# A change to a kernel

A Trainium2 kernel in raw Bass. Each change is traced through the code before it is run; then its result is given, and at the end why.

## The inputs

The reference program's inputs, by name, type and shape:

~~~text
x: float32 [32, 64, 256]
ctx_512: float32 [32, 64, 64]
L0_attn_q_w: float32 [256, 256]
L0_attn_q_b: float32 [256]
L0_attn_k_w: float32 [256, 256]
L0_attn_k_b: float32 [256]
L0_attn_v_w: float32 [256, 256]
L0_attn_v_b: float32 [256]
L0_attn_o_w: float32 [256, 256]
L0_attn_o_b: float32 [256]
L0_xattn_q_norm_w: float32 [256]
L0_xattn_k_norm_w: float32 [64]
L0_xattn_w_out: float32 [256, 256]
L0_ffn_Wq: float32 [256, 256]
L0_ffn_Wk: float32 [256, 256]
L0_ffn_Wv: float32 [256, 256]
L0_ffn_Wo: float32 [256, 256]
L0_ffn_w_ln1: float32 [256]
L0_ffn_w_ln2: float32 [256]
L0_ffn_Wr: float32 [8, 256]
L0_ffn_Wg: float32 [8, 512, 256]
L0_ffn_Wu: float32 [8, 512, 256]
L0_ffn_Wd: float32 [8, 256, 512]
L1_attn_w_qkv: float32 [384, 256]
L1_attn_b_qkv: float32 [384]
L1_attn_w_out: float32 [256, 256]
L1_attn_b_out: float32 [256]
L1_xattn_Wq: float32 [2048, 256]
L1_xattn_w_kc_q: float32 [16, 128, 192]
L1_xattn_w_kc_kv: float32 [16, 128, 64]
L1_xattn_W_qr: float32 [16, 192, 64]
L1_xattn_W_kr: float32 [16, 64, 64]
L1_xattn_Wo: float32 [256, 2048]
L1_ffn_weight_up: float32 [1024, 256]
L1_ffn_weight_down: float32 [256, 1024]
L1_ffn_norm_weight: float32 [256]
L1_ffn_gamma: float32 [256]
~~~

## The kernel

This version passes the check below. Parts that the changes do not touch are left out, as marked.

~~~python
from collections import namedtuple
from contextlib import ExitStack
import numpy as np
import concourse.bass as bass
from concourse import mybir
ALU = mybir.AluOpType
ACT = mybir.ActivationFunctionType
AX = mybir.AxisListType
F32 = mybir.dt.float32
BF16 = mybir.dt.bfloat16
F32R = mybir.dt.float32r
U32 = mybir.dt.uint32
B, S, D = 32, 64, 256
DC = 64
P = 128
PAIRS = B // 2
TOK = B * S
KC = D // P
# ... lines 19 to 25 left out
ROUND = 1.5 * 2.0 ** 23
# ... lines 27 to 76 left out
    def __init__(self, sem, base=0):
        self.sem, self.base = sem, base
def pipelined(eng, groups, per, stages, margin=2):
    deepest = max(lag for _, lag in stages)
    first = min(groups, -(-(deepest + margin) // per))
    for unit in range(first * per):
        for stage, lag in stages:
            if unit >= lag:
                stage((unit - lag) // per, (unit - lag) % per)
    if first < groups:
        with eng.Fori(first, groups) as i:
            for u in range(per):
                for stage, lag in stages:
                    stage(i + (u - lag) // per, (u - lag) % per)
    for unit in range(groups * per, groups * per + deepest):
        for stage, lag in stages:
            if unit - lag < groups * per:
                stage((unit - lag) // per, (unit - lag) % per)
def wait_done(eng, sem, unit, times=1):
    eng.wait_ge(sem.sem, sem.base + (unit + 1) * times)
def wait_freed(eng, sem, unit, back, times=1):
    if isinstance(unit, int) and unit < back:
        return
    eng.wait_ge(sem.sem, sem.base + (unit + 1 - back) * times)
def least(value, limit):
    return min(value, limit) if isinstance(value, int) else value
def decoder(nc, dram, out):
    with ExitStack() as ctx:
        def sbuf(name, shape, dt=F32):
            return ctx.enter_context(nc.sbuf_tensor(name, shape, dt))
        def signals_of(prefix, names):
            return {n: Signal(ctx.enter_context(nc.semaphore(f"{prefix}_{n}"))) for n in names.split()}
# ... lines 109 to 134 left out
        T, SM = part(tables, TABLES), part(small, SMALL)
# ... lines 136 to 140 left out
        wk = part(work, [("xts", 512), ("qT", 512), ("kT", 512), ("kbd", 2048), ("vbd", 1024), ("sd", 2048),
                         ("pT", 1024), ("avT", 512), ("xn", 512), ("xo", 512), ("xe", 512)])
        xts = wk.xts.rearrange("p (b k t) -> p b k t", b=2, k=KC)
        qT = wk.qT.rearrange("p (b a t) -> p b a t", b=2, a=2)
        kT = wk.kT.rearrange("p (b a t) -> p b a t", b=2, a=2)
        kbd = wk.kbd.rearrange("p (b n) -> p b n", b=2)
        vbd = wk.vbd.rearrange("p (b n) -> p b n", b=2)
        sd = wk.sd.rearrange("p (b n) -> p b n", b=2)
        pT = wk.pT.rearrange("p (n t) -> p n t", n=8)
        avT = wk.avT.rearrange("p (b a t) -> p b a t", b=2, a=2)
        xn = wk.xn.rearrange("p (b c) -> p b c", b=2)
        xo = wk.xo.rearrange("p (b c) -> p b c", b=2)
        xe = wk.xe.rearrange("p (b k t) -> p b k t", b=2, k=KC)
        q_lat = nc.dram_tensor("latent_queries", (P, H1 // 2, TOK), F32, kind="Internal").ap()
        ld = sems("ld", "x0 xt0 early0 x xt ctx tables causal small early l1a latent ffn expert0 expert1")
        setup = sems("setup", "ones causal ident")
        stored = sems("out", "y")
        POST = "y stats aggr eps rstd xn x_stored ss ms rr xo xtr xe xt_stored"
        def stat_cols(slot, j, n=1):
            return stat[:, slot * 64 + j:slot * 64 + j + n]
        def dve_add_residual(L, i, slot, unit, pair, acc, out_ready, acc_times=1):
# ... lines 162 to 165 left out
            if L.rms:
                wait_freed(nc.vector, L.s.xo, unit, 2)
            nc.vector.tensor_tensor(xn[:, slot], acc, X[:, pair, :], ALU.add).then_inc(L.s.y.sem, 1)
        def dve_norm_stats(L, unit, slot):
# ... lines 170 to 175 left out
            nc.vector.tensor_scalar(stat_cols(slot, 10), stat_cols(slot, 9), LN_EPS, None, ALU.add).then_inc(L.s.eps.sem, 1)
        def pool_rstd(L, unit, slot):
            wait_done(nc.gpsimd, L.s.eps, unit)
            nc.gpsimd.tensor_tensor(stat_cols(slot, 11), stat_cols(slot, 10), T.negsq, ALU.pow).then_inc(L.s.rstd.sem, 1)
        def dve_norm(L, unit, slot):
            wait_done(nc.vector, L.s.rstd, unit)
            nc.vector.tensor_scalar(xn[:, slot], xn[:, slot], stat_cols(slot, 8), stat_cols(slot, 11),
                                    ALU.subtract, ALU.mult).then_inc(L.s.xn.sem, 1)
        def pool_store_x(L, unit, slot, pair):
            wait_done(nc.gpsimd, L.s.xn if L.norm else L.s.y, unit)
            if L.twice:
                nc.gpsimd.tensor_tensor(X[:, pair, :], X[:, pair, :], xn[:, slot], ALU.add).then_inc(L.s.x_stored.sem, 1)
            else:
                nc.gpsimd.tensor_copy(X[:, pair, :], xn[:, slot]).then_inc(L.s.x_stored.sem, 1)
        def act_square(L, unit, slot):
            wait_done(nc.scalar, L.s.xn if L.norm else L.s.y, unit)
            wait_freed(nc.scalar, L.s.xtr if L.transposes else L.s.xo, unit, 2)
            nc.scalar.activation(xo[:, slot], xn[:, slot], ACT.Square, accum_out=stat_cols(slot, 12)).then_inc(L.s.ss.sem, 1)
        def dve_mean_square(L, unit, slot):
            wait_done(nc.vector, L.s.ss, unit)
            nc.vector.tensor_scalar(stat_cols(slot, 13), stat_cols(slot, 12), 1.0 / D, L.rms, ALU.mult,
                                    ALU.add).then_inc(L.s.ms.sem, 1)
        def pool_rms(L, unit, slot):
            wait_done(nc.gpsimd, L.s.ms, unit)
            nc.gpsimd.tensor_tensor(stat_cols(slot, 14), stat_cols(slot, 13), T.negsq, ALU.pow).then_inc(L.s.rr.sem, 1)
        def dve_scale_rms(L, unit, slot):
            wait_done(nc.vector, L.s.rr, unit)
            nc.vector.tensor_scalar(xo[:, slot], xn[:, slot], stat_cols(slot, 14), None, ALU.mult).then_inc(L.s.xo.sem, 1)
        def pe_transpose_x(L, unit, slot):
            wait_done(nc.tensor, L.s.xo if L.rms else L.s.xn, unit)
            wait_freed(nc.tensor, L.s.xe, unit, 1)
# ... lines 207 to 210 left out
            src = xo if L.rms else xn
            for kc in range(KC):
                mm = nc.tensor.transpose(ps[:, 5, kc * P:(kc + 1) * P], src[:, slot, kc * P:(kc + 1) * P], T.ident)
            mm.then_inc(L.s.xtr.sem, 1)
        def act_copy_xt(L, unit, slot):
            wait_done(nc.scalar, L.s.xtr, unit)
            if L.router:
                wait_freed(nc.scalar, L.s.xt_stored, unit, 2)
                wait_freed(nc.scalar, L.s.routed, unit, 2)
            for kc in range(KC):
                scale = L.xt_scale[:, kc:kc + 1] if L.xt_scale is not None else 1.0
                dst = xe[:, slot, kc, :] if L.router else XT[:, kc, bass.ds(unit * P, P)]
                a = nc.scalar.activation(dst, ps[:, 5, kc * P:(kc + 1) * P], ACT.Copy, scale=scale)
            a.then_inc(L.s.xe.sem, 1)
        def pool_store_xt(L, unit, slot, pair):
            wait_done(nc.gpsimd, L.s.xe, unit)
            high = x_parts[:, 0, :, bass.ds(pair * P, P)]
            nc.gpsimd.tensor_copy(high, xe[:, slot]).then_inc(L.s.x_high.sem, 1)
            wait_done(nc.gpsimd, L.s.x_high, unit)
            nc.gpsimd.tensor_tensor(x_parts[:, 1, :, bass.ds(pair * P, P)], xe[:, slot], high.bitcast(F32),
                                    ALU.subtract).then_inc(L.s.xt_stored.sem, 1)
        def wait_sublayer(eng, L):
            eng.wait_ge(L.s.x_stored.sem, L.s.x_stored.base + PAIRS)
            if L.router:
                wait_done(eng, L.s.lg, PAIRS - 1)
            if L.transposes:
                wait_done(eng, L.s.xt_stored if L.router else L.s.xe, PAIRS - 1)
            elif L.rms:
                wait_done(eng, L.s.xo, PAIRS - 1)
        lin = named(bias_x=True, norm=True, rms=1e-5, transposes=False, router=False, xt_scale=None, twice=False,
                              s=sems("lin", POST + " ready xts q_psum kv_psum qb kb vb low ex qk kvz kvz_masked att "
                                     "den rden an atr anT o xb vones"))
        qk = wk.kbd[:, 0:1024].rearrange("p (b n) -> p b n", b=2)
        qk_exp = wk.pT.rearrange("p (b n) -> p b n", b=2)
        v_one = wk.sd[:, 0:544].rearrange("p (b h n) -> p b h n", b=2, h=2)
        kvz = wk.sd[:, 544:1632].rearrange("p (b q n) -> p b q n", b=2, q=4)
        an = wk.qT.rearrange("p (b n) -> p b n", b=2)
        lin_rec = scores_inv
        def lin_pool():
            s = lin.s
            pool = nc.gpsimd
            pool.memset(v_one[:, :, :, 128:136], 1.0).then_inc(s.vones.sem, 1)
            cross_keys_pool()
            pool.wait_ge(ld.xt0.sem, ld.xt0.base + 16)
            pool.wait_ge(ld.x0.sem, ld.x0.base + 16)
            pool.wait_ge(ld.small.sem, ld.small.base + 16)
            pool.wait_ge(ld.tables.sem, ld.tables.base + 16)
            def load(i, k):
                u = 2 * i + k
                if isinstance(u, int) and u == FIRST:
                    pool.wait_ge(ld.xt.sem, ld.xt.base + 16)
                    pool.wait_ge(ld.x.sem, ld.x.base + 16)
                wait_freed(pool, s.kv_psum, u, 2)
                pool.tensor_copy(xts[:, k], XT[:, :, bass.ds(u * P, P)]).then_inc(s.xts.sem, 1)
# ... lines 265 to 273 stand in the diff
            pe.wait_ge(ld.early0.sem, ld.early0.base + 16)
            pe.wait_ge(ld.tables.sem, ld.tables.base + 16)
            def project(i, k):
                u = 2 * i + k
                wait_done(pe, s.xts, u)
                wait_freed(pe, s.qb, u, 2)
                for m in range(2):
                    for kc in range(KC):
                        mm = pe.matmul(ps[:, 2 + k, m * P:(m + 1) * P], early.l0_q[:, kc * D + m * P:kc * D + (m + 1) * P],
                                       xts[:, k, kc], start=kc == 0, stop=kc == 1)
                mm.then_inc(s.q_psum.sem, 1)
                wait_freed(pe, s.kb, u, 2)
                wait_freed(pe, s.vb, u, 2)
                for kc in range(KC):
                    mm = pe.matmul(ps[:, k, :], xts[:, k, kc], early.l0_kv[:, kc * 512:(kc + 1) * 512],
                                   start=kc == 0, stop=kc == 1)
                mm.then_inc(s.kv_psum.sem, 1)
            def sums(i, k):
                u = 2 * i + k
                wait_done(pe, s.qk, u)
                wait_done(pe, s.vb, u)
                pe.wait_ge(s.vones.sem, s.vones.base + 1)
                wait_freed(pe, s.kvz_masked, u, 1)
                for b in range(2):
                    for h in range(2):
                        r = slice(64 * b, 64 * b + 64)
                        mm = pe.matmul(ps[:, 4 + b, h * 136:(h + 1) * 136], qk[r, k, 256 + h * P:256 + (h + 1) * P],
                                       v_one[r, k, h, :], start=True, stop=True)
                mm.then_inc(s.kvz.sem, 1)
            def attend(i, k):
                u = 2 * i + k
                wait_done(pe, s.kvz_masked, u)
                wait_freed(pe, s.an, u, 1)
                for b in range(2):
                    for h in range(2):
                        mm = pe.matmul(ps[64 * b:64 * b + 64, 6, h * 136:(h + 1) * 136],
                                       qk[:, k, h * P + 64 * b:h * P + 64 * b + 64], kvz[:, k, 2 * b + h, :],
                                       start=True, stop=True)
                mm.then_inc(s.att.sem, 1)
            def turn(i, k):
                u = 2 * i + k
                wait_done(pe, s.an, u)
                wait_freed(pe, s.y, u, 1)
                for h in range(2):
                    mm = pe.transpose(ps[:, 7, 256 + h * P:256 + (h + 1) * P], an[:, k, h * P:(h + 1) * P], T.ident)
                mm.then_inc(s.atr.sem, 1)
            def project_out(i, k):
                u = 2 * i + k
                wait_done(pe, s.anT, u)
                wait_freed(pe, s.y, u, 1)
# ... lines 324 to 330 stand in the diff
            act.wait_ge(ld.small.sem, ld.small.base + 16)
            act.wait_ge(ld.tables.sem, ld.tables.base + 16)
            act.activation(ident_bf[:, :], T.ident, ACT.Copy).then_inc(setup.ident.sem, 1)
            def bias_q(i, k):
                u = 2 * i + k
                wait_done(act, s.q_psum, u)
                wait_freed(act, s.att, u, 2)
                for m in range(2):
                    a = act.activation(qk[:, k, m * P:(m + 1) * P], ps[:, 2 + k, m * P:(m + 1) * P], ACT.Identity,
                                       bias=SM.l0_qb[:, m:m + 1])
                a.then_inc(s.qb.sem, 1)
            def exponent(i, k):
                u = 2 * i + k
                wait_done(act, s.low, u)
                act.activation(qk_exp[:, k], qk_exp[:, k], ACT.Exp).then_inc(s.ex.sem, 1)
            def copy_att(i, k):
                u = 2 * i + k
# ... lines 348 to 355 stand in the diff
            dve.wait_ge(ld.small.sem, ld.small.base + 16)
            dve.wait_ge(ld.tables.sem, ld.tables.base + 16)
            def bias_kv(i, k):
                u = 2 * i + k
                wait_done(dve, s.kv_psum, u)
                wait_freed(dve, s.kvz, u, 2)
                dve.tensor_tensor(qk[:, k, 256:512], ps[:, k, 0:256], SM.l0_kvb[:, 0:256], ALU.add).then_inc(s.kb.sem, 1)
                dve.tensor_tensor(v_one[:, k, :, 0:P], ps[:, k, 256:512].rearrange("p (h n) -> p h n", h=2),
                                  SM.l0_kvb[:, 256:512].rearrange("p (h n) -> p h n", h=2), ALU.add).then_inc(s.vb.sem, 1)
            def low(i, k):
                u = 2 * i + k
                wait_done(dve, s.qb, u)
                wait_done(dve, s.kb, u)
                wait_freed(dve, s.qk, u, 2)
                dve.tensor_scalar(qk_exp[:, k], qk[:, k], 0.0, None, ALU.min).then_inc(s.low.sem, 1)
            def elu(i, k):
                u = 2 * i + k
                wait_done(dve, s.ex, u)
                dve.scalar_tensor_tensor(out=qk[:, k], in0=qk[:, k], scalar=0.0, in1=qk_exp[:, k], op0=ALU.max,
                                         op1=ALU.add).then_inc(s.qk.sem, 1)
            def keep_heads(i, k):
                u = 2 * i + k
                wait_done(dve, s.kvz, u)
                wait_freed(dve, s.att, u, 2)
                mask = T.kvz_mask[:, None, :].broadcast_to([P, 2, 136])
                for b in range(2):
                    ins = dve.tensor_tensor(kvz[:, k, 2 * b:2 * b + 2, :], ps[:, 4 + b, 0:272].rearrange("p (h n) -> p h n", h=2),
                                            mask, ALU.mult)
                ins.then_inc(s.kvz_masked.sem, 1)
            def divide(i, k):
                u = 2 * i + k
                wait_done(dve, s.att, u)
                both = ps[:, 6, 0:272].rearrange("p (h n) -> p h n", h=2)
                den = scores_sum[:, k, :]
                dve.tensor_scalar(den.rearrange("p (h n) -> p h n", h=2), both[:, :, 128:136], 1e-6, None,
                                  ALU.add).then_inc(s.den.sem, 1)
                wait_done(dve, s.den, u)
                dve.reciprocal(lin_rec[:, k, :], den).then_inc(s.rden.sem, 1)
                wait_done(dve, s.rden, u)
                wait_freed(dve, s.atr, u, 2)
                for h in range(2):
                    rec = lin_rec[:, k, 8 * h:8 * h + 8, None].broadcast_to([P, 8, 16])
                    ins = dve.tensor_tensor(an[:, k, h * P:(h + 1) * P].rearrange("p (n e) -> p n e", n=8),
                                            both[:, h, 0:P].rearrange("p (n e) -> p n e", n=8), rec, ALU.mult)
                ins.then_inc(s.an.sem, 1)
            def post1(i, k):
                u = 2 * i + k
                dve_add_residual(lin, i, k, u, u, ps[:, 7, 0:D], s.o)
                dve_norm_stats(lin, u, k)
            def post3(i, k):
                u = 2 * i + k
                wait_freed(dve, lin.s.xo, u, 1)
                dve_mean_square(lin, u, k)
            def post4(i, k):
                u = 2 * i + k
                wait_done(dve, s.rr, u)
# ... lines 412 to 419 stand in the diff
        soft_sems = signals_of("soft", SOFT + " " + POST)
        counted = {n: 0 for n in (SOFT + " " + POST).split()}
        def soft(kind, drop, **k):
            signals = {}
            for n in counted:
                if n in drop.split():
                    continue
                signals[n] = Signal(soft_sems[n].sem, counted[n])
                times = k.get("upp", 1) if n in UNIT_STEPS else 1
                times *= {"rope": 3, "av": 2 if kind == "latent" else 1}.get(n, 1)
                counted[n] += 1 if n == "zero" else PAIRS * times
            if kind == "self0":
                signals["y"] = Signal(soft_sems["own_y"].sem)
            project = 1 if kind == "cross" else 0
            n = project + (1 if kind == "latent" else 2)
            turn_x = n + 5 if k.get("rms") else n + 4
            lags = named(project=project, scores=n, values_in=n + 1, turn=n + 2, out=n + 3, turn_x=turn_x, route=turn_x + 1)
            return named(**{**dict(lags=lags, kind=kind, upp=1, bias_x=False, norm=True, rms=None, transposes=True, router=False,
                                   xt_scale=None, v_ahead=3, masked=False, twice=False, s=named(**signals)), **k})
        QUANT = "xw amax gam inv_gam q1 q2 part down own_y"
        def only(names):
            return " ".join(n for n in counted if n not in names.split())
        cross = soft("cross", QUANT + " xt_stored x_high xts qk_psum v_psum xb avT1 routed lg", scale=0.25, rms=1e-5, xt_scale=SM.ln1, masked=True, v_ahead=None)
        causal_self = soft("self0", QUANT + " y rope qk_t xq kst xb avT1 stats aggr eps rstd xn", scale=0.25, norm=False, rms=1e-5,
                           xt_scale=SM.ln2, router=True, masked=True, twice=True)
        grouped = soft("self1", QUANT + " xt_stored x_high rope qk_t xq kst avT1 ss ms rr xo routed lg", scale=8.0 ** -0.5, bias_x=True, upp=2, v_ahead=1)
        latent = soft("latent", "x_high rope xq xts kbd qk_psum v_psum xb ss ms rr xo routed lg xtr xe xt_stored " + QUANT, scale=1.0,
                      v_ahead=None, transposes=False)
        ffn = soft("ffn", only("ss ms rr xw amax gam inv_gam q1 q2 xo xtr xe scored exped pt0 pt1 ptc0 ptc1 part down o y stats aggr "
                               "eps rstd xn x_stored"), transposes=False)
        qry = named(**signals_of("qry", "q mult add t out"), high=Signal(lin.s.ex.sem, PAIRS), low=Signal(lin.s.qk.sem, PAIRS),
                    sent=[Signal(ld.x0.sem, 16), Signal(ld.xt0.sem, 16)],
                    back=[Signal(ld.expert0.sem, 16 * E // 2), Signal(ld.expert1.sem, 16 * E // 2)])
        xq = wk.xts.rearrange("p (b n) -> p b n", b=2)
        kst = kT[:, :, 1, :]
        k_rope = mid[:, 0:1024].rearrange("p (t n) -> p t n", t=PAIRS)
        rope_w = mid[:, 1024:1536].rearrange("p (b n) -> p b n", b=2)
        k_tmp = mid[:, 1536:4608].rearrange("p (b t n) -> p b t n", b=3, t=PAIRS)
        qts = wk.kbd.rearrange("p (b h t) -> p b h t", b=2, h=8)
        fold_o = big[:, 4096:6144].rearrange("p (n c) -> p n c", n=8)
        cT = work[:, 0:1024].rearrange("p (n t) -> p n t", n=8)
        logits = sbuf("logits", [P, PAIRS, E])
        def at(L, i, k):
            return 2 * L.upp * i + k, k % 2, 2 * i + k // L.upp, k // L.upp, k % L.upp
        def run(eng, L, stages):
            pipelined(eng, PAIRS // 2, 2 * L.upp, stages, margin=2 * L.upp)
        def soft_pe(L):
            s, pe = L.s, nc.tensor
            def project(i, k):
                u, us, p, slot, a = at(L, i, k)
                if a:
# ... lines 471 to 490 left out
            def project_values(i, k):
# ... lines 492 to 497 left out
                wait_freed(pe, s.xe, p, L.v_ahead + 1)
# ... lines 499 to 535 left out
            def turn(i, k):
# ... lines 537 to 582 left out
            def project_out(i, k):
# ... lines 584 to 602 left out
            def route(i, k):
                u, us, p, slot, a = at(L, i, k)
                wait_done(pe, s.xe, p)
                pe.wait_ge(s.vbd.sem, s.vbd.base + least(p + 2 + L.v_ahead, PAIRS))
                for kc in range(KC):
                    mm = pe.matmul(ps[:, 5, 0:E], xe[:, slot, kc], early.f_r[:, kc * E:(kc + 1) * E], start=kc == 0, stop=kc == 1)
                mm.then_inc(s.routed.sem, 1)
            g = L.lags
            stages = [(turn, g.turn), (scores, g.scores)] + ([(route, g.route)] if L.router else []) + [(project_out, g.out)]
            stages += ([(turn_x, g.turn_x)] if L.transposes else []) + [(project, g.project)]
            run(pe, L, stages + ([(project_values, g.values_in)] if L.kind in ("self0", "self1") else []) + [(values, g.turn)])
        def soft_act(L):
# ... lines 615 to 667 left out
            def exponent(i, k):
# ... lines 669 to 671 left out
            def square(i, k):
                u, us, p, slot, a = at(L, i, k)
                act_square(L, p, slot)
# ... lines 675 to 699 left out
            stages = [(copy_pt, g.turn)] + ([(copy_logits, g.route)] if L.router else []) + ([(square, g.out + 1)] if L.rms else [])
            stages += [(copy_xt, g.turn_x)] if L.transposes else []
            stages += [(exponent, g.scores), (copy_qkv, g.project)]
            stages += [(copy_av, g.turn), (spread_v, g.values_in)]
            run(act, L, stages)
        def soft_dve(L):
# ... lines 706 to 712 left out
            def below_top(i, k):
# ... lines 714 to 716 left out
                dve.tensor_tensor(sd[:, us].rearrange("p (n t) -> p n t", t=64), bank(us),
                                  scores_max[:, us, :, None].broadcast_to([P, 16, 64]), ALU.subtract).then_inc(s.subbed.sem, 1)
            def inverse_sum(i, k):
                u, us, p, slot, a = at(L, i, k)
                wait_done(dve, s.exped, u)
                dve.tensor_reduce(scores_sum[:, us], sd[:, us].rearrange("p (n t) -> p n t", t=64), AX.X,
                                  ALU.add).then_inc(s.summed.sem, 1)
# ... lines 724 to 731 left out
            def spread_v(i, k):
# ... lines 733 to 738 left out
                for b in range(2):
                    rb = slice(64 * b, 64 * b + 64)
                    for x in range(2):
# ... lines 742 to 745 left out
                        ins = dve.tensor_tensor(dst, src, bias, ALU.add)
# ... lines 747 to 753 left out
            def add(p, slot):
# ... lines 755 to 758 left out
            stages = [(copy_pt, g.turn)] + ([(post(lambda p, slot: dve_scale_rms(L, p, slot)), g.out + 2)] if L.rms else [])
            if L.rms:
                stages += [(post(lambda p, slot: dve_mean_square(L, p, slot)), g.out + 1)]
            stages += [(top, g.scores), (below_top, g.scores), (post(add), g.out), (inverse_sum, g.scores)]
            if L.norm:
                stages += [(post(lambda p, slot: dve_norm(L, p, slot)), g.out)]
# ... lines 765 to 767 left out
        def soft_pool(L):
            s, pool = L.s, nc.gpsimd
            pool.memset(wk.vbd, 0.0).then_inc(s.zero.sem, 1)
            def load(i, k):
# ... lines 772 to 774 left out
                if L.kind in ("cross", "latent"):
# ... lines 776 to 791 left out
                    for m in range(2):
                        ins = pool.tensor_tensor(xq[:, slot, m * P:(m + 1) * P].rearrange("p (c g d) -> p c g d", c=2, g=4),
                                                 by_tile(xr)[:, m], by_tile(part2)[:, m], ALU.add)
# ... lines 795 to 798 left out
                if L.bias_x:
                    pool.tensor_tensor(X[:, p, :], X[:, p, :], SM.l1_ob, ALU.add).then_inc(s.xb.sem, 1)
# ... lines 801 to 813 left out
            def divide(i, k):
# ... lines 815 to 826 left out
            if L.rms:
                stages += [(post(lambda p, slot: pool_rms(L, p, slot)), g.out + 1)]
            if L.norm:
                stages += [(post(lambda p, slot: pool_rstd(L, p, slot)), g.out)]
            stages += [(divide, g.scores), (post(lambda p, slot: pool_store_x(L, p, slot, p)), g.out), (spread_k, g.project)]
# ... lines 832 to 834 left out
        def cross_keys_dve():
# ... lines 836 to 847 left out
            step(dve.tensor_reduce(ss, sq, AX.X, ALU.add))
            dve.tensor_scalar(ss, ss, 1.0 / DC, 1e-5, ALU.mult, ALU.add).then_inc(s.key_ms.sem, 1)
# ... lines 850 to 858 left out
            dve.tensor_tensor(k_rope, sq, part2, ALU.add).then_inc(s.keys.sem, 1)
# ... lines 860 to 883 left out
        h_full = wk.kbd[:, 0:1024].rearrange("p (b n) -> p b n", b=2)
        silu = wk.sd.rearrange("p (b n) -> p b n", b=2)[:, :, 0:512]
        CHUNKS, MT = TOK // GT, I // P
        def route_dve():
# ... lines 888 to 893 left out
            dve.tensor_tensor(share[:, 0], best[:, :, 1], best[:, :, 0], ALU.subtract).then_inc(moe.gap.sem, 1)
# ... lines 895 to 897 left out
            dve.tensor_scalar(share[:, 1], share[:, 0], 1.0, None, ALU.add).then_inc(moe.one.sem, 1)
# ... lines 899 to 913 left out
            dve.tensor_tensor(cw[:, :, :].rearrange("p e t -> p t e"), hot[:, 0], hot[:, 1], ALU.add).then_inc(moe.cw.sem, 1)
# ... lines 915 to 919 left out
        def moe_pe():
# ... lines 921 to 947 left out
            pipelined(pe, E // 2, 2 * CHUNKS, [(gate_up, 0), (down, 1)])
        def moe_act():
# ... lines 950 to 963 left out
            pipelined(act, E // 2, 2 * CHUNKS, [(gate, 0)])
        def moe_dve():
            dve = nc.vector
            def gated(i, k):
                u, us, e, slot, c = moe_place(i, k)
                wait_freed(dve, moe.down, u, 2, 4)
                for m in range(MT + 1):
# ... lines 971 to 974 left out
                    if m:
                        wait_done(dve, moe.h_high, MT * u + m - 1)
                        dve.tensor_tensor(hidden[:, us, 1, m - 1], h_full[:, (m - 1) % 2], hidden[:, us, 0, m - 1].bitcast(F32),
                                          ALU.subtract).then_inc(moe.h_low.sem, 1)
            def accumulate(i, k):
# ... lines 980 to 982 left out
                for t in range(4):
# ... lines 984 to 987 left out
                    dve.scalar_tensor_tensor(out=X[:, q], in0=ps[:, 4 + t, 0:D], scalar=cwe[:, slot, q:q + 1], in1=X[:, q],
                                             op0=ALU.mult, op1=ALU.add).then_inc(moe.acc.sem, 1)
            pipelined(dve, E // 2, 2 * CHUNKS, [(gated, 0), (accumulate, 1)])
# ... lines 991 to 993 left out
        def split_expert(e):
# ... lines 995 to 999 left out
            pool.tensor_tensor(w_parts[e % 2][:, 1], raw[e % 2], w_parts[e % 2][:, 0].bitcast(F32), ALU.subtract).then_inc(moe.w_low.sem, 1)
# ... lines 1001 to 1013 left out
        norm = named(stats=Signal(moe.top.sem, PAIRS), aggr=Signal(moe.idx.sem, PAIRS), eps=Signal(moe.gap.sem, 1),
                     rstd=Signal(moe.ex.sem, 1), x=Signal(lin.s.an.sem, PAIRS), xtr=Signal(lin.s.atr.sem, PAIRS),
                     xe=Signal(lin.s.anT.sem, PAIRS))
# ... lines 1017 to 1019 left out
        def norm_dve():
# ... lines 1021 to 1027 left out
            dve.tensor_scalar(norm_rstd, norm_moments[:, :, 1], LN_EPS, None, ALU.add).then_inc(norm.eps.sem, 1)
            dve.wait_ge(norm.rstd.sem, norm.rstd.base + 1)
            for p in range(PAIRS):
                dve.tensor_scalar(X[:, p, :], X[:, p, :], norm_moments[:, p, 0:1], norm_rstd[:, p:p + 1], ALU.subtract,
# ... lines 1032 to 1035 left out
        def norm_pe():
            for n in range(PAIRS // 2):
# ... lines 1038 to 1042 left out
                mm.then_inc(norm.xtr.sem, 1)
        def norm_act():
            for n in range(PAIRS // 2):
                nc.scalar.wait_ge(norm.xtr.sem, norm.xtr.base + n + 1)
                nc.scalar.activation(XT[:, :, 2 * n * P:2 * (n + 1) * P], ps[:, n, :].rearrange("p (k t) -> p k t", k=KC),
                                     ACT.Copy).then_inc(norm.xe.sem, 1)
        fold = named(**signals_of("fold", "psum act dve kv"), low=Signal(lin.s.low.sem, PAIRS),
                     x_high=Signal(lin.s.kb.sem, PAIRS), x_low=Signal(lin.s.vb.sem, PAIRS))
# ... lines 1051 to 1100 left out
        def fold_copies_dve():
            dve = nc.vector
            for n, (kind, at0, by) in enumerate(steps):
                bank = ps[:, n % 8, :]
                if kind == "q":
# ... lines 1106 to 1108 left out
                    dve.tensor_tensor(parts[1], bank[:, 0:KC * QC].rearrange("p (k x n) -> p k x n", k=KC, x=2),
                                      parts[0].bitcast(F32), ALU.subtract).then_inc(fold.dve.sem, 1)
# ... lines 1111 to 1115 left out
            for at0 in range(8):
                dve.wait_ge(fold.act.sem, H1 + 8 + at0 + 1)
                dve.tensor_tensor(fold_s[1][:, at0 // 2, at0 % 2], fold_s_full[:, at0 // 2, at0 % 2],
                                  fold_s[0][:, at0 // 2, at0 % 2].bitcast(F32), ALU.subtract).then_inc(fold.low.sem, 1)
# ... lines 1120 to 1124 left out
        def split_x_pool():
            for n in range(TOK // GT):
                nc.gpsimd.wait_ge(fold.x_high.sem, fold.x_high.base + n + 1)
                nc.gpsimd.tensor_tensor(XT_r[:, :, chunk(n)], XT[:, :, chunk(n)], x_high[:, :, chunk(n)].bitcast(F32),
                                        ALU.subtract).then_inc(fold.x_low.sem, 1)
        def rotate_kv_dve():
# ... lines 1131 to 1139 left out
            dve.tensor_tensor(ctx_tok[:, :, :], t1, t2, ALU.add).then_inc(fold.kv.sem, 1)
# ... lines 1141 to 1145 left out
        def query_pe():
# ... lines 1147 to 1161 left out
            def to_keys(i, k):
                u = 4 * i + k
                wait_freed(pe, qry.out, u, 1, 2)
                for pair in range(2):
                    pe.wait_ge(qry.low.sem, qry.low.base + 3 * u + 2 + pair)
# ... lines 1167 to 1172 left out
            pipelined(pe, TOK // GT, 4, [(make, 0), (to_keys, 1)])
# ... lines 1174 to 1176 left out
        def query_dve():
            dve = nc.vector
            def low(u, t, b):
                wait_rotated_freed(dve, u, t)
                wait_done(dve, qry.high, 3 * u + t)
                dve.tensor_tensor(rotated[:, 1, t], turned[:, b, 0::2], rotated[:, 0, t].bitcast(F32), ALU.subtract).then_inc(qry.low.sem, 1)
            def mult(i, k):
                u = 4 * i + k
                for t in range(3):
# ... lines 1186 to 1188 left out
                    wait_freed(dve, qry.low, j, 2)
# ... lines 1190 to 1194 left out
                    if t:
                        low(u, t - 1, 1 - b)
                    elif not (isinstance(u, int) and u < 1):
                        low(u - 1, 2, 1 - b)
            pipelined(dve, TOK // GT, 4, [(mult, 0)])
            low(4 * (TOK // GT) - 1, 2, (3 * 3 + 2) % 2)
        def query_pool():
            pool = nc.gpsimd
            def combine(i, k):
                u = 4 * i + k
                for t in range(3):
# ... lines 1206 to 1208 left out
                    pool.tensor_tensor(turned[:, b, 0], turned[:, b, 0], turned[:, b, 1], ALU.subtract)
                    pool.tensor_tensor(turned[:, b, 2], turned[:, b, 2], turned[:, b, 3], ALU.add).then_inc(qry.add.sem, 1)
            pipelined(pool, TOK // GT, 4, [(combine, 0)])
        def query_act():
            act = nc.scalar
            def high(i, k):
                u = 4 * i + k
                for t in range(3):
                    b = (3 * k + t) % 2
                    wait_rotated_freed(act, u, t)
                    wait_done(act, qry.add, 3 * u + t)
# ... lines 1220 to 1226 left out
            pipelined(act, TOK // GT, 4, [(copy, 1), (high, 0)])
        def query_sync():
# ... lines 1229 to 1234 left out
            sp.dma_start(mid[:, 0:4096], dram["ffn"]).then_inc(ld.ffn.sem, 16)
# ... lines 1236 to 1239 left out
                sp.dma_start(qts[:, p % 2], q_lat[:, :, p * P:(p + 1) * P]).then_inc(qry.back[p % 2].sem, 16)
        tern = sems("tern", "sums total mean inv scaled rounded up down gs")
        fw = part(mid, FFN)
        up_q = XT[:, 0, 0:KC * HID // 2].bitcast(BF16)
        tst = sbuf("tst", [P, 8])
        xq_t = sbuf("xq_t", [P, 2, KC, P], BF16)
        gs = small[:, pieces(SMALL)[0]["f_gamma"][0]:pieces(SMALL)[0]["f_gamma"][1]]
        def ternary_dve():
            dve = nc.vector
            dve.wait_ge(ld.ffn.sem, 16)
            for n, w in enumerate((fw.up, fw.down)):
                dve.tensor_reduce(tst[:, n:n + 1], w, AX.X, ALU.add, apply_absolute_value=True).then_inc(tern.sums.sem, 1)
            dve.wait_ge(tern.total.sem, 1)
            dve.tensor_scalar(tst[:, 2:4], ps[:, 0, 0:2], 1.0 / (D * HID), 1e-8, ALU.mult, ALU.max).then_inc(tern.mean.sem, 1)
            dve.wait_ge(tern.mean.sem, 1)
            dve.reciprocal(tst[:, 4:6], tst[:, 2:4]).then_inc(tern.inv.sem, 1)
            dve.wait_ge(tern.inv.sem, 1)
            for n, w in enumerate((fw.up, fw.down)):
                dve.tensor_scalar(w, w, tst[:, 4 + n:5 + n], ROUND, ALU.mult, ALU.add).then_inc(tern.scaled.sem, 1)
                dve.wait_ge(tern.scaled.sem, n + 1)
                dve.tensor_scalar(w, w, ROUND, 1.0, ALU.subtract, ALU.min).then_inc(tern.rounded.sem, 1)
                dve.wait_ge(tern.rounded.sem, n + 1)
                dve.tensor_scalar((up_q, down_q)[n], w, -1.0, None, ALU.max).then_inc((tern.up, tern.down)[n].sem, 1)
            dve.tensor_scalar(gs, SM.f_gamma, tst[:, 3:4], None, ALU.mult).then_inc(tern.gs.sem, 1)
        def ternary_pe():
            nc.tensor.wait_ge(tern.sums.sem, 2)
            nc.tensor.matmul(ps[:, 0, 0:2], ones[:, :], tst[:, 0:2], start=True, stop=True).then_inc(tern.total.sem, 1)
        ffn_pT = big_r[:, 0:4096].rearrange("p (b x n t) -> p b x n t", b=2, x=2, n=8)
        down_q = mid_r[:, KC * HID:KC * HID + HID // P * D]
        def run_ffn(eng, stages):
            pipelined(eng, PAIRS // 4, 4, [((lambda i, k, f=f: f(4 * i + k, k % 2, k)), lag) for f, lag in stages], margin=4)
        def ffn_act():
            s, act = ffn.s, nc.scalar
            def square(p, slot, quad):
                wait_freed(act, s.xo, p, 2)
                act.activation(xo[:, slot], X[:, p, :], ACT.Square, accum_out=stat_cols(slot, 12)).then_inc(s.ss.sem, 1)
            def copy_x(p, slot, quad):
                wait_done(act, s.xtr, p)
                wait_freed(act, s.scored, p, 2)
                act.activation(xq_t[:, slot], ps[:, 5, 0:256].rearrange("p (k t) -> p k t", k=KC), ACT.Copy).then_inc(s.xe.sem, 1)
            def gate(p, slot, quad):
                wait_done(act, s.scored, p)
                wait_done(act, s.part, p)
                wait_freed(act, s.pt1, p, 2)
                for n in range(2):
                    ins = act.activation(sd[:, slot, n * 512:(n + 1) * 512], ps[:, n, :], ACT.Silu, scale=stat_cols(quad, 20))
                ins.then_inc(s.exped.sem, 1)
            def high_part(p, slot, quad):
                wait_freed(act, s.o, p, 2)
                for half, full in enumerate((s.pt0, s.pt1)):
                    wait_done(act, full, p)
                    act.activation(ffn_pT[:, slot, 0, 4 * half:4 * half + 4], ps[:, 2 + half, :].rearrange("p (n t) -> p n t", n=4),
# ... lines 1292 to 1300 stand in the diff
            def mean_square(p, slot, quad):
# ... lines 1302 to 1308 stand in the diff
                dve.tensor_reduce(stat_cols(slot, 16), xw[:, slot], AX.X, ALU.max, apply_absolute_value=True).then_inc(s.amax.sem, 1)
                wait_done(dve, s.amax, p)
                dve.tensor_scalar(stat_cols(slot, 17), stat_cols(slot, 16), 1e-8, None, ALU.max).then_inc(s.gam.sem, 1)
                wait_done(dve, s.gam, p)
                wait_freed(dve, s.exped, p, 4)
                dve.reciprocal(stat_cols(slot, 18), stat_cols(slot, 17)).then_inc(s.inv_gam.sem, 1)
                dve.tensor_scalar(stat_cols(quad, 20), stat_cols(slot, 17), 1.0 / 127.0, tst[:, 2:3], ALU.mult,
# ... lines 1316 to 1326 stand in the diff
                    high = ffn_pT[:, slot, 0, 4 * half:4 * half + 4]
                    dve.tensor_tensor(ffn_pT[:, slot, 1, 4 * half:4 * half + 4], ps[:, 2 + half, :].rearrange("p (n t) -> p n t", n=4),
                                      high.bitcast(F32), ALU.subtract).then_inc(s.ptc1.sem, 1)
            def add(p, slot, quad):
                wait_done(dve, s.o, p)
                wait_freed(dve, s.x_stored, p, 2)
                dve.tensor_tensor(xn[:, slot], ps[:, 7, 0:D], gs, ALU.mult).then_inc(s.down.sem, 1)
                wait_done(dve, s.down, p)
                dve.scalar_tensor_tensor(out=xn[:, slot], in0=X[:, p, :], scalar=2.0, in1=xn[:, slot], op0=ALU.mult,
                                         op1=ALU.add).then_inc(s.y.sem, 1)
                dve_norm_stats(ffn, p, slot)
            run_ffn(dve, [(add, 6), (low_part, 4), (quantize, 1), (lambda p, slot, quad: dve_norm(ffn, p, slot), 6), (mean_square, 0)])
        def ffn_pe():
            s, pe = ffn.s, nc.tensor
            pe.wait_ge(tern.up.sem, 1)
            pe.wait_ge(tern.down.sem, 1)
            def turn_x(p, slot, quad):
                wait_done(pe, s.xo, p)
                wait_freed(pe, s.xe, p, 1)
                for kc in range(KC):
                    mm = pe.transpose(ps[:, 5, kc * P:(kc + 1) * P], xo[:, slot, kc * P:(kc + 1) * P], T.ident)
                mm.then_inc(s.xtr.sem, 1)
            def up(p, slot, quad):
                wait_done(pe, s.xe, p)
                wait_freed(pe, s.exped, p, 1)
                for n in range(2):
                    for kc in range(KC):
                        mm = pe.matmul(ps[:, n, :], xq_t[:, slot, kc], up_q[:, kc * HID + n * 512:kc * HID + (n + 1) * 512],
                                       start=kc == 0, stop=kc == 1)
                mm.then_inc(s.scored.sem, 1)
            def turn(p, slot, quad):
                wait_done(pe, s.exped, p)
                for half, full in ((0, s.pt0), (1, s.pt1)):
                    if not (isinstance(p, int) and p < 1):
                        pe.wait_ge(s.ptc1.sem, s.ptc1.base + 2 * p - 1 + half)
                    for n in range(4):
                        mm = pe.transpose(ps[:, 2 + half, n * P:(n + 1) * P], sd[:, slot, (4 * half + n) * P:(4 * half + n + 1) * P],
                                          T.ident)
                    mm.then_inc(full.sem, 1)
            def down(p, slot, quad):
                wait_done(pe, s.ptc1, p, 2)
                wait_freed(pe, s.y, p, 1)
                for n in range(8):
                    for x in range(2):
                        mm = pe.matmul(ps[:, 7, 0:D], ffn_pT[:, slot, x, n], down_q[:, n * D:(n + 1) * D],
                                       start=n + x == 0, stop=n + x == 8)
                mm.then_inc(s.o.sem, 1)
            run_ffn(pe, [(turn, 4), (turn_x, 2), (down, 5), (up, 3)])
        STOP = 6
        LAST = {1: lin, 2: cross, 3: None, 4: grouped, 5: latent, 6: ffn}[STOP]
        block = ctx.enter_context(nc.Block())
# ... lines 1378 to 1406 left out
        def _(pool):
            pool.memset(ones[:, :], 1.0).then_inc(setup.ones.sem, 1)
            lin_pool()
            wait_sublayer(pool, lin)
# ... lines 1411 to 1420 left out
            pool.wait_ge(norm.xe.sem, norm.xe.base + PAIRS // 2)
# ... lines 1422 to 1431 left out
        def _(pe):
            lin_pe()
            wait_sublayer(pe, lin)
# ... lines 1435 to 1444 left out
            pe.wait_ge(norm.xe.sem, norm.xe.base + PAIRS // 2)
# ... lines 1446 to 1451 left out
            pe.wait_ge(fold.low.sem, fold.low.base + 8)
# ... lines 1453 to 1460 left out
        def _(act):
            lin_act()
            wait_sublayer(act, lin)
# ... lines 1464 to 1484 left out
        def _(dve):
            cross_keys_dve()
            lin_dve()
            wait_sublayer(dve, lin)
# ... lines 1489 to 1497 left out
            dve.wait_ge(norm.xe.sem, norm.xe.base + PAIRS // 2)
# ... lines 1499 to 1520 left out
def layouts(i):
# ... lines 1522 to 1533 left out
    xo = i["L0_xattn_w_out"].T.reshape(4, 2, 2, 16, D).transpose(2, 1, 0, 3, 4).reshape(D, D)
    early = {
        "l0_q": halves(i["L0_attn_q_w"].T), "l0_kv": halves(np.concatenate([i["L0_attn_k_w"].T, i["L0_attn_v_w"].T], 1)),
        "l0_o": halves(i["L0_attn_o_w"].T), "x_o": halves(xo), "f_q": halves(i["L0_ffn_Wq"].T), "f_k": halves(i["L0_ffn_Wk"].T),
# ... lines 1538 to 1547 left out
    ffn = {"up": halves(i["L1_ffn_weight_up"].T), "down": halves(i["L1_ffn_weight_down"].T)}
    experts = [pack({"gate": halves(i["L0_ffn_Wg"][e].T), "up": halves(i["L0_ffn_Wu"][e].T),
                     "down": halves(i["L0_ffn_Wd"][e].T)}, EXPERT) for e in range(E)]
    return {
        "x": np.ascontiguousarray(x), "x_t": halves(np.ascontiguousarray(x.T)), "ctx": i["ctx_512"].reshape(TOK, DC),
        "tables": shape_tables(), "causal": causal_table(), "small": pack(small, SMALL), "early": pack(early, EARLY),
        "l1a": pack(l1a, L1A), "latent": pack(latent, LATENT), "ffn": pack(ffn, FFN), "experts": np.stack(experts, 0),
# ... lines 1555 to 1566 left out
~~~

## The check

Each version is built for the chip and then run in the instruction-level simulator with its race detector on. The run must end, and the outputs must be finite and agree with the reference within bounds. A version can fail by a data race, a semaphore race, a deadlock, NaN or inf, wrong values, a read of memory that it has not written, or a refusal by the build. The simulator fills memory that was never written with NaN and refuses most reads of bytes that still belong to an earlier tile. The race detector takes semaphore waits and drains, with what follows from them, as order. Queue order serves between TensorE's matmuls and transposes, except in the row-tile case below; on another engine it does not order a compute instruction's write after an earlier compute instruction's read, whatever the distance. It also counts as data races, when nothing orders them, two engines on one PSUM bank and 32-partition quadrant, reads included; two matmuls from different row tiles of one tiling mode into one bank and quadrant; and two Pool instructions in which different Q7 cores both read or both write the same 16 partitions, the cores being counted from each operand's start partition. A wait on an engine's compute instruction covers its earlier compute instructions. Most reads of SBUF or PSUM bytes last written under another tensor's name are refused, padding included.

## Change 1, to the kernel above

~~~diff
--- before.py
+++ after.py
@@ -265,9 +265,9 @@
                 pool.tensor_tensor(X[:, u, :], X[:, u, :], SM.l0_ob, ALU.add).then_inc(s.xb.sem, 1)
             pipelined(pool, PAIRS // 2, 2, [
                 (load, 0),
-                (lambda i, k: pool_rstd(lin, 2 * i + k, k), 4),
-                (lambda i, k: pool_store_x(lin, 2 * i + k, k, 2 * i + k), 4),
-                (lambda i, k: pool_rms(lin, 2 * i + k, k), 4)])
+                (lambda i, k: pool_rms(lin, 2 * i + k, k), 6),
+                (lambda i, k: pool_rstd(lin, 2 * i + k, k), 5),
+                (lambda i, k: pool_store_x(lin, 2 * i + k, k, 2 * i + k), 5)])
         def lin_pe():
             s = lin.s
             pe = nc.tensor
@@ -324,7 +324,7 @@
                 for h in range(2):
                     mm = pe.matmul(ps[:, 7, 0:D], avT[:, k, h], early.l0_o[:, h * D:(h + 1) * D], start=h == 0, stop=h == 1)
                 mm.then_inc(s.o.sem, 1)
-            pipelined(pe, PAIRS // 2, 2, [(attend, 2), (project, 0), (sums, 1), (project_out, 3), (turn, 2)])
+            pipelined(pe, PAIRS // 2, 2, [(project_out, 4), (attend, 2), (project, 0), (turn, 3), (sums, 1)])
         def lin_act():
             s = lin.s
             act = nc.scalar
@@ -348,8 +348,8 @@
                 wait_done(act, s.atr, u)
                 wait_freed(act, s.o, u, 2)
                 act.activation(avT[:, k], ps[:, 7, 256:512].rearrange("p (a t) -> p a t", a=2), ACT.Copy).then_inc(s.anT.sem, 1)
-            pipelined(act, PAIRS // 2, 2, [(bias_q, 0), (exponent, 0), (copy_att, 2),
-                                            (lambda i, k: act_square(lin, 2 * i + k, k), 3)])
+            pipelined(act, PAIRS // 2, 2, [(bias_q, 0), (exponent, 0), (copy_att, 3),
+                                            (lambda i, k: act_square(lin, 2 * i + k, k), 5)])
         def lin_dve():
             s = lin.s
             dve = nc.vector
@@ -412,8 +412,8 @@
                 dve.tensor_scalar(XT[:, :, bass.ds(u * P, P)], xn[:, k].rearrange("p (a c) -> p a c", a=2),
                                   stat_cols(k, 14), None, ALU.mult).then_inc(s.xo.sem, 1)
             pipelined(dve, PAIRS // 2, 2, [
-                (divide, 2), (bias_kv, 0), (low, 0), (keep_heads, 1), (post1, 3), (elu, 0),
-                (lambda i, k: dve_norm(lin, 2 * i + k, k), 3), (post3, 3), (post4, 3)])
+                (post4, 6), (divide, 2), (bias_kv, 0), (low, 0), (post3, 5), (keep_heads, 1), (post1, 4), (elu, 0),
+                (lambda i, k: dve_norm(lin, 2 * i + k, k), 4)])
         SOFT = ("rope qk_t xts xq kst qk_psum v_psum q k kbd vbd scored maxed subbed exped summed inv normed pt0 pt1 ptc0 ptc1 "
                 "av avT avT1 o xb routed lg zero xw amax gam inv_gam q1 q2 part down own_y x_high")
         UNIT_STEPS = "scored maxed subbed exped summed inv normed pt0 pt1 ptc0 ptc1 av avT".split()
@@ -1292,9 +1292,17 @@
                                    ACT.Copy).then_inc(s.ptc0.sem, 1)
             run_ffn(act, [(high_part, 4), (copy_x, 2), (gate, 3), (square, 0)])
         def ffn_pool():
+            s, pool = ffn.s, nc.gpsimd
+            def to_integers(p, slot, quad):
+                xw = wk.xe.rearrange("p (b n) -> p b n", b=2)[:, slot]
+                wait_done(pool, s.q1, p)
+                pool.tensor_scalar(xw, xw, ROUND, ROUND, ALU.add, ALU.subtract).then_inc(s.q2.sem, 1)
+                wait_done(pool, s.q2, p)
+                wait_freed(pool, s.xtr, p, 2)
+                pool.tensor_scalar(xo[:, slot], xw, 127.0, -127.0, ALU.min, ALU.max).then_inc(s.xo.sem, 1)
             run_ffn(nc.gpsimd, [(lambda p, slot, quad: pool_rstd(ffn, p, slot), 6),
                                 (lambda p, slot, quad: pool_rms(ffn, p, slot), 0),
-                                (lambda p, slot, quad: pool_store_x(ffn, p, slot, p), 6)])
+                                (lambda p, slot, quad: pool_store_x(ffn, p, slot, p), 6), (to_integers, 1)])
         def ffn_dve():
             s, dve = ffn.s, nc.vector
             xw = wk.xe.rearrange("p (b n) -> p b n", b=2)
@@ -1302,7 +1310,7 @@
                 dve_mean_square(named(s=s, rms=1e-6), p, slot)
             def quantize(p, slot, quad):
                 wait_done(dve, s.rr, p)
-                wait_freed(dve, s.q1, p, 2)
+                wait_freed(dve, s.xo, p, 2)
                 dve.scalar_tensor_tensor(out=xw[:, slot], in0=X[:, p, :], scalar=stat_cols(slot, 14), in1=SM.f_nw, op0=ALU.mult,
                                          op1=ALU.mult).then_inc(s.xw.sem, 1)
                 wait_done(dve, s.xw, p)
@@ -1316,11 +1324,6 @@
                                   ALU.mult).then_inc(s.part.sem, 1)
                 wait_done(dve, s.inv_gam, p)
                 dve.tensor_scalar(xw[:, slot], xw[:, slot], 127.0, stat_cols(slot, 18), ALU.mult, ALU.mult).then_inc(s.q1.sem, 1)
-                wait_done(dve, s.q1, p)
-                dve.tensor_scalar(xw[:, slot], xw[:, slot], ROUND, ROUND, ALU.add, ALU.subtract).then_inc(s.q2.sem, 1)
-                wait_done(dve, s.q2, p)
-                wait_freed(dve, s.xtr, p, 2)
-                dve.tensor_scalar(xo[:, slot], xw[:, slot], 127.0, -127.0, ALU.min, ALU.max).then_inc(s.xo.sem, 1)
             def low_part(p, slot, quad):
                 for half in range(2):
                     dve.wait_ge(s.ptc0.sem, s.ptc0.base + 2 * p + half + 1)
~~~

### Trace

1. The hunks, in order.
   - Pool list of `lin`: rms lag 4→6, rstd and `pool_store_x` lag 4→5, and rms now stands ahead of rstd. Semaphores ms, rr, eps, rstd, xn, x_stored.
   - PE list: `project_out` lag 3→4 and first, `turn` lag 2→3. PSUM bank 7, semaphores o, atr, y.
   - ACT list: `copy_att` lag 2→3, `act_square` lag 3→5. Semaphores atr, anT, ss.
   - DVE list: `post4` lag 6 first, `post3` lag 5 after `low`, `post1` and `dve_norm` lag 4.
   - `ffn_pool`: new `to_integers` at lag 1, with two Pool `tensor_scalar` on `xw` and `xo`, semaphores q1, q2, xo, xtr.
   - `quantize`: the free wait moves from q1 to xo.
   - `quantize`: rounding and clamp removed, with their waits on q1, q2 and xtr.

2. Prologue lengths, from `first = min(groups, -(-(deepest + margin) // per))` with groups 8, per 2, margin 2. PE (deepest 4) unrolls 3 groups, units 0 to 5. ACT (5) unrolls 4 groups, units 0 to 7. DVE and Pool (6) unroll 4 groups. Unit 5 is therefore plain Python numbers on all four engines.

3. Order at unit m after the change:
   - PE: project_out(m-4), attend(m-2), project(m), turn(m-3), sums(m-1).
   - ACT: bias_q(m), exponent(m), copy_att(m-3), act_square(m-5).
   - DVE: post4(m-6), divide(m-2), bias_kv(m), low(m), post3(m-5), keep_heads(m-1), post1(m-4), elu(m), dve_norm(m-4).
   - Pool: load(m), rms(m-6), rstd(m-5), store_x(m-5).

4. Can Pool and DVE hold each other? `dve_norm(m-4)` needs rstd(m-4), issued at Pool unit m+1. Ahead of it there stand load(m+1), which needs kv_psum(m-1), and rms(m-5), which needs ms(m-5) from `post3` at DVE unit m, earlier than `dve_norm`. `eps` of m-4 comes from `dve_norm_stats` in `post1`, also earlier. These two engines alone have no cycle. `post4(m-6)` needs rr(m-6) from Pool unit m, whose ms came at DVE unit m-1, so that pair is in order too.

5. Units 0 to 4 by hand. Unit 2: attend(0), with kvz_masked(0) from DVE unit 1; divide(0) follows. Unit 3: turn(0) waits an(0); its `wait_freed(pe, s.y, u, 1)` is skipped because 0 < 1. Then copy_att(0) runs. Unit 4: project_out(0) takes anT(0), post1(0) takes o(0) and brings y to 1, turn(1) waits y ≥ 1, and copy_att(1) follows. `post3` does not exist before unit 5, so DVE reaches post1(0) freely. `dve_norm(0)` waits for rstd(0), at Pool unit 5 behind load(5), which needs kv_psum(3) only. These units complete.

6. Unit 5, DVE. `post4` is absent (5 < 6). divide(3) needs att(3), from PE unit 5 after project_out(1), whose anT(1) came from ACT unit 4 and whose `wait_freed(pe, s.y, u, 1)` needs y ≥ 1. bias_kv(5) needs kv_psum(5) from project(5). low(5) needs qb(5) from ACT. Then post3(0): `wait_freed(dve, lin.s.xo, u, 1)` is skipped for unit 0, and `wait_done(nc.vector, L.s.ss, unit)` needs ss ≥ 1.

7. Who raises ss? Only `act_square`, by `.then_inc(L.s.ss.sem, 1)`. For unit 0 it stands at ACT unit 5, last in the list. Its own wait on xn(0) is met by DVE unit 4. Ahead of it stands copy_att(2), with `wait_done(act, s.atr, u)`, so atr ≥ 3.

8. Who raises atr to 3? turn(2), at PE unit 5. It waits an(2), from divide(2) at DVE unit 4, which is met. It also has `wait_freed(pe, s.y, u, 1)`: with u = 2 and back = 1, this is `wait_ge(y, base + 2)`.

9. Who raises y to 2? post1(1), through `nc.vector.tensor_tensor(xn[:, slot], acc, X[:, pair, :], ALU.add).then_inc(L.s.y.sem, 1)`. It runs at DVE unit 5, as lag 4 gives 5 - 4 = 1. The DVE list puts `(post3, 5)` ahead of `(post1, 4)`, so post1(1) is issued only after the DVE has passed post3(0).

10. Does an edge of this loop give way? A `wait_ge` holds the engine's instruction stream at that point, and the Trainium skill's "PSUM — Partial Sum Buffer" states that the ScalarE and VectorE queues are strict FIFO. The edges are:
   - DVE post3(0) waits for ss ≥ 1, from ACT act_square(0).
   - ACT act_square(0) is behind copy_att(2), which waits for atr ≥ 3, from PE turn(2).
   - PE turn(2) waits for y ≥ 2, from DVE post1(1).
   - DVE post1(1) is behind post3(0).

   Nothing printed in `lin` raises these counters elsewhere. The left-out lines 162 to 165 precede the y increment inside `post1`, after `post3`, so they cannot open the loop. All four engines stop: Pool ends at rms(0), which needs ms(0) from post3(0).

11. The old lists as a cross-check. There `post1` at lag 3 preceded `post3` at lag 3, and turn(m-2) waited for y of m-3, issued before `post3` of that unit. The ss wait did not stand in front of that y. Only the new DVE order, with the new lags, closes the loop.

12. Memory safety of the lin move, briefly. Bank 7 stays ordered: `turn` waits y for the earlier accumulator read, and `project_out` waits anT and y. `xn[:, k]` for post1(m-4) against post4(m-6): post4 precedes it, and `wait_freed(nc.vector, L.s.xo, unit, 2)` in `dve_add_residual` states the order. No race appears ahead of the stop.

13. The ffn hunks. Removed waits on q1, q2 and xtr reappear in `to_integers`. Its operands are SBUF fp32 tiles and immediates, so Pool's lack of PSUM access does not matter. `quantize` rewrites `xw` after xo of p-2, which follows Pool's last `xw` read. For cycles: DVE quantize(p) needs xo(p-2), from an earlier Pool step, and Pool's rms(p+1) ahead of to_integers(p) needs mean_square(p+1), after dve_norm(p-5), whose rstd is first in that Pool step. No second fault is found here, and the run does not reach ffn.

14. Weighing: the loop in step 10 is met on every schedule, at unit 5 of the first layer, since it consists only of in-order streams and counters. The forecast is a deadlock in `lin`.

Verdict before the run: it deadlocks (chance of passing: 3 in 100).

### Result

The version deadlocked.

~~~text
DeadlockException: Deadlock detected!
simulate(): machine quiescent with 22 timeline(s) still parked — deadlock:
  core 0 I-11060: parked on SemWait { wait: SyncWait { sync_type: semaphore, id: 143, ant_name: Some("lin_kvz"), wait_mode: sem_ge_imm, wait_value: Some(4), wait_reg: None }, receive_overhead_ns: 11 }
  core 0 I-1755: parked on SemWait { wait: SyncWait { sync_type: semaphore, id: 119, ant_name: Some("lin_y"), wait_mode: sem_ge_imm, wait_value: Some(1), wait_reg: None }, receive_overhead_ns: 29 }
  core 0 I-216: parked on SemWait { wait: SyncWait { sync_type: semaphore, id: 122, ant_name: Some("lin_eps"), wait_mode: sem_ge_imm, wait_value: Some(1), wait_reg: None }, receive_overhead_ns: 35 }
[cut]
~~~

## Trying a fix

The message, which is cut, parks earlier than step 10's loop: `lin_kvz` ≥ 4, `lin_y` ≥ 1 and `lin_eps` ≥ 1. At unit 4 the DVE holds in keep_heads(3), which needs kvz(3) from sums(3). PE has sums(3) behind turn(1), whose `wait_freed(pe, s.y, u, 1)` needs y ≥ 1. Only post1(0) raises y to 1, and the new DVE list puts it behind keep_heads(3). Pool's rstd(0) lacks eps from the same post1(0). Step 5 overlooked keep_heads. Lag 4 for `post1` after `keep_heads` set this off. Step 10's loop through post3(0) would follow at unit 5. The repair issues post1(m-4) ahead of both post3(m-5) and keep_heads(m-1). Swapping `turn` and `sums` on PE would open only the first loop.

~~~diff
--- before.py
+++ after.py
@@ -413,5 +413,5 @@
                                   stat_cols(k, 14), None, ALU.mult).then_inc(s.xo.sem, 1)
             pipelined(dve, PAIRS // 2, 2, [
-                (post4, 6), (divide, 2), (bias_kv, 0), (low, 0), (post3, 5), (keep_heads, 1), (post1, 4), (elu, 0),
+                (post4, 6), (divide, 2), (bias_kv, 0), (low, 0), (post1, 4), (post3, 5), (keep_heads, 1), (elu, 0),
                 (lambda i, k: dve_norm(lin, 2 * i + k, k), 4)])
         SOFT = ("rope qk_t xts xq kst qk_psum v_psum q k kbd vbd scored maxed subbed exped summed inv normed pt0 pt1 ptc0 ptc1 "
~~~

post1(m-4) needs o(m-4), from the first PE stage of unit m, whose waits end in unit m-1. Its y then frees turn(m-3), so copy_att, act_square and sums proceed, and post3 and keep_heads are met. post4(m-6) still precedes post1, so the `xo` wait holds, and bank 7 keeps its y, anT and o order. The remaining risk is the ffn move to Pool, which has not yet run, and left-out waits inside `post1`. Neither looks likely to fail. Chance of passing: 88 in 100.

The patched version passed the check.

The pass bears out the patch, in the simulator and not on a chip. It cures the fault, adds no wait and keeps every lag of the change; only the stage order of `post3` and `keep_heads` ahead of `post1` is given up. "Lag 4 for `post1` after `keep_heads` set this off" is false: that order is old, and the PE list's move of `sums` behind `turn` is new. The ffn hunks were never run alone.

## Why change 1 failed

A wait holds everything later in its stream, so the rule comes from the code's list order: no stage may stand behind a wait whose producer waits in turn on that stage's later work, issued behind the wait.

Before the change PE had `(sums, 1), (project_out, 3), (turn, 2)`, so in each trip kvz came before any wait on y, although `keep_heads` already preceded `post1` on DVE. The new PE list has `(turn, 3), (sums, 1)`, and that took the protection away. The second loop is closed by `post3` ahead of `post1`, together with the new lags; `post1` ahead of both stages opens the two.

On a chip. It would hang too, since the Trainium skill's "Debugging Trainium Hangs" names unsatisfiable semaphore waits as a cause; not run there.

The trace in hindsight. The trace reached the outcome by a wrong cause: step 10's cycle starts at unit 5, but the run stops at unit 4.

Step 5 decided it wrongly: "DVE reaches post1(0) freely" and "These units complete". It left out `keep_heads(3)`, which stands ahead of `post1(0)`. Step 6's "anT(1) came from ACT unit 4" fails with it, since `turn(1)` never runs, and so does step 7's xn(0) "met by DVE unit 4", since `dve_norm` follows `post1`. Step 10's "Pool ends at rms(0)" is false: Pool is parked on eps ≥ 1, at rstd of unit 0. Step 11's "Only the new DVE order, with the new lags, closes the loop" does not hold for the loop that stopped the run: there the PE list's move of `sums` behind `turn`, which step 1 does not list, is new. Step 14's "met on every schedule, at unit 5" is false: the stop comes at unit 4.

The loop of step 10 does stand in the code, unreached; the patched version puts `post1` ahead of `post3`, so it is gone there. That the ffn hunks bring no fault with the rest in place is shown by the pass, in the simulator only.

To carry over. When stage lists of several engines are reordered in a software pipeline, check for each waiting stage, in the prologue from the first trip where all its partners exist, in the loop and in the epilogue, that its producer is not held, directly or through other engines, by a wait on this same engine's later work.
